# Final node phase: turning the softmax sums into per-node reciprocals with PE transposes taken straight from the accumulator, in two parts

A Trainium2 kernel in raw Bass, reviewed for correctness before it was run.

## The reference

~~~python
import numpy as np
import jax
import jax.numpy as jnp
def _softmax(x, axis=-1):
    return jax.nn.softmax(x, axis=axis)
def _gelu(x):
    return jax.nn.gelu(x, approximate=True)
def _silu(x):
    return jax.nn.silu(x)
def _sigmoid(x):
    return jax.nn.sigmoid(x)
def _layernorm(x, axis=-1, eps=1e-05):
    m = jnp.mean(x, axis=axis, keepdims=True)
    v = jnp.var(x, axis=axis, keepdims=True)
    return (x - m) / jnp.sqrt(v + eps)
def _scatter_add(tgt, idx, src, axis=0):
    return tgt.at[idx].add(src)
def _segment_sum(src, seg, n):
    return jax.ops.segment_sum(src, seg, n)
kernel_name = 'mk_gnn_resnorm_d2_gnn_r8_43d098'
def setup_inputs(seed: int=0):
    np.random.seed(seed)
    _w = jnp.asarray
    def _rec_inputs():
        import jax
        import jax.numpy as jnp
        _gk = jax.random.key(seed)
        x = -0.000202 + 1 * jax.random.normal(jax.random.fold_in(_gk, 1), (6250, 128), jnp.float32)
        src = jax.random.randint(jax.random.fold_in(_gk, 2), (100000,), 0, 6250, jnp.int32)
        dst = jnp.minimum((6250 * jax.random.uniform(jax.random.fold_in(_gk, 3), (100000,)) ** 2.0).astype(jnp.int32), 49999)
        _o = jnp.argsort(dst, stable=True)
        src = src[_o]
        dst = dst[_o]
        edge_attr_64 = 1.36993e-05 + 0.999972 * jax.random.normal(jax.random.fold_in(_gk, 12), (100000, 64), jnp.float32)
        edge_weight = jax.random.uniform(jax.random.fold_in(_gk, 13), (100000,), jnp.float32, 0.0, 1)
        return (x, src, dst, edge_attr_64, edge_weight)
    x, src, dst, edge_attr_64, edge_weight = _rec_inputs()
    def _L0_gnn_setup():
        import jax, jax.numpy as jnp
        import numpy as np
        N_NODES = 6250
        N_EDGES = 100000
        HID = 128
        key = jax.random.key(seed)
        ks = jax.random.split(key, 10)
        s_msg = 1.0 / np.sqrt(2 * HID + 1)
        s_u1 = 1.0 / np.sqrt(2 * HID)
        s_u2 = 1.0 / np.sqrt(HID)
        return {'z': jax.random.normal(ks[0], (N_NODES, HID), dtype=jnp.float32), 'edge_weight': jax.random.uniform(ks[1], (N_EDGES,), dtype=jnp.float32), 'edge_src': jax.random.randint(ks[2], (N_EDGES,), 0, N_NODES), 'edge_dst': jax.random.randint(ks[3], (N_EDGES,), 0, N_NODES), 'Wm': jax.random.normal(ks[4], (2 * HID + 1, HID), dtype=jnp.float32) * s_msg, 'bm': jax.random.normal(ks[5], (HID,), dtype=jnp.float32) * s_msg, 'W1': jax.random.normal(ks[6], (2 * HID, HID), dtype=jnp.float32) * s_u1, 'b1': jax.random.normal(ks[7], (HID,), dtype=jnp.float32) * s_u1, 'W2': jax.random.normal(ks[8], (HID, HID), dtype=jnp.float32) * s_u2, 'b2': jax.random.normal(ks[9], (HID,), dtype=jnp.float32) * s_u2}
    _L0_gnn_all = _L0_gnn_setup()
    _L0_gnn_in = {k: v for k, v in _L0_gnn_all.items() if k in ('Wm', 'bm', 'W1', 'b1', 'W2', 'b2')}
    del _L0_gnn_all
    def _L1_gnn_setup():
        import jax, jax.numpy as jnp
        import numpy as np
        N, E, D, DE, M, K = (2500, 40000, 128, 64, 3, 3)
        def _seg_softmax(x, seg, n):
            m = jax.ops.segment_max(x, seg, num_segments=n)
            e = jnp.exp(x - m[seg])
            z = jax.ops.segment_sum(e, seg, num_segments=n)
            return e / z[seg]
        key = jax.random.key(seed)
        ks = jax.random.split(key, 16)
        s = 0.05
        return {'node_features': jax.random.normal(ks[0], (N, D), jnp.float32), 'edge_features': jax.random.normal(ks[1], (E, DE), jnp.float32), 'src': jax.random.randint(ks[2], (E,), 0, N, jnp.int32), 'dst': jax.random.randint(ks[3], (E,), 0, N, jnp.int32), 'node_att_W': jax.random.normal(ks[4], (K, D, D), jnp.float32) * s, 'rel_att_W': jax.random.normal(ks[5], (M, D, D), jnp.float32) * s, 'rel_att_W1': jax.random.normal(ks[6], (M, DE, D), jnp.float32) * s, 'rel_att_b1': jax.random.normal(ks[7], (M, D), jnp.float32) * s, 'rel_att_W2': jax.random.normal(ks[8], (M, D), jnp.float32) * s, 'rel_att_b2': jax.random.normal(ks[9], (M,), jnp.float32) * s, 'node_fc_W': jax.random.normal(ks[10], (D, D), jnp.float32) * s, 'node_fc_b': jnp.zeros((D,), jnp.float32), 'edge_fc_W': jax.random.normal(ks[11], (DE, DE), jnp.float32) * s, 'edge_fc_b': jnp.zeros((DE,), jnp.float32), 'out_fc_W': jax.random.normal(ks[12], (2 * D, D), jnp.float32) * s, 'out_fc_b': jnp.zeros((D,), jnp.float32), 'gate_W': jax.random.normal(ks[13], (D, 1), jnp.float32) * s, 'gate_b': jnp.zeros((1,), jnp.float32)}
    _L1_gnn_all = _L1_gnn_setup()
    _L1_gnn_in = {k: v for k, v in _L1_gnn_all.items() if k in ('node_att_W', 'rel_att_W', 'rel_att_W1', 'rel_att_b1', 'rel_att_W2', 'rel_att_b2', 'node_fc_W', 'node_fc_b', 'edge_fc_W', 'edge_fc_b', 'out_fc_W', 'out_fc_b', 'gate_W', 'gate_b')}
    del _L1_gnn_all
    return {'x': x, 'src': src, 'dst': dst, 'edge_attr_64': edge_attr_64, 'edge_weight': edge_weight, 'L0_gnn_Wm': _L0_gnn_in['Wm'], 'L0_gnn_bm': _L0_gnn_in['bm'], 'L0_gnn_W1': _L0_gnn_in['W1'], 'L0_gnn_b1': _L0_gnn_in['b1'], 'L0_gnn_W2': _L0_gnn_in['W2'], 'L0_gnn_b2': _L0_gnn_in['b2'], 'L1_gnn_node_att_W': _L1_gnn_in['node_att_W'], 'L1_gnn_rel_att_W': _L1_gnn_in['rel_att_W'], 'L1_gnn_rel_att_W1': _L1_gnn_in['rel_att_W1'], 'L1_gnn_rel_att_b1': _L1_gnn_in['rel_att_b1'], 'L1_gnn_rel_att_W2': _L1_gnn_in['rel_att_W2'], 'L1_gnn_rel_att_b2': _L1_gnn_in['rel_att_b2'], 'L1_gnn_node_fc_W': _L1_gnn_in['node_fc_W'], 'L1_gnn_node_fc_b': _L1_gnn_in['node_fc_b'], 'L1_gnn_edge_fc_W': _L1_gnn_in['edge_fc_W'], 'L1_gnn_edge_fc_b': _L1_gnn_in['edge_fc_b'], 'L1_gnn_out_fc_W': _L1_gnn_in['out_fc_W'], 'L1_gnn_out_fc_b': _L1_gnn_in['out_fc_b'], 'L1_gnn_gate_W': _L1_gnn_in['gate_W'], 'L1_gnn_gate_b': _L1_gnn_in['gate_b']}
def reference(x, src, dst, edge_attr_64, edge_weight, L0_gnn_Wm, L0_gnn_bm, L0_gnn_W1, L0_gnn_b1, L0_gnn_W2, L0_gnn_b2, L1_gnn_node_att_W, L1_gnn_rel_att_W, L1_gnn_rel_att_W1, L1_gnn_rel_att_b1, L1_gnn_rel_att_W2, L1_gnn_rel_att_b2, L1_gnn_node_fc_W, L1_gnn_node_fc_b, L1_gnn_edge_fc_W, L1_gnn_edge_fc_b, L1_gnn_out_fc_W, L1_gnn_out_fc_b, L1_gnn_gate_W, L1_gnn_gate_b):
    import jax
    import jax.numpy as jnp
    def _L0_gnn_ref(z, edge_weight, edge_src, edge_dst, Wm, bm, W1, b1, W2, b2):
        import jax, jax.numpy as jnp
        import numpy as np
        N_NODES = 6250
        N_EDGES = 100000
        HID = 128
        n, H = z.shape
        Wd, Ws, ww = (Wm[:H], Wm[H:2 * H], Wm[2 * H])
        msgs = z[edge_dst] @ Wd + z[edge_src] @ Ws + edge_weight[:, None] * ww[None, :] + bm
        agg = jax.ops.segment_max(msgs, edge_dst, num_segments=n)
        deg = jax.ops.segment_sum(jnp.ones_like(edge_weight), edge_dst, num_segments=n)
        agg = jnp.where(deg[:, None] > 0, agg, jnp.zeros((), dtype=z.dtype))
        W1a, W1b = (W1[:H], W1[H:])
        hidden = jax.nn.relu(z @ W1a + agg @ W1b + b1)
        return hidden @ W2 + b2
    def _L1_gnn_ref(node_features, edge_features, src, dst, node_att_W, rel_att_W, rel_att_W1, rel_att_b1, rel_att_W2, rel_att_b2, node_fc_W, node_fc_b, edge_fc_W, edge_fc_b, out_fc_W, out_fc_b, gate_W, gate_b):
        import jax, jax.numpy as jnp
        import numpy as np
        N, E, D, DE, M, K = (2500, 40000, 128, 64, 3, 3)
        def _seg_softmax(x, seg, n):
            m = jax.ops.segment_max(x, seg, num_segments=n)
            e = jnp.exp(x - m[seg])
            z = jax.ops.segment_sum(e, seg, num_segments=n)
            return e / z[seg]
        n = node_features.shape[0]
        kk = node_att_W.shape[0]
        mm = rel_att_W.shape[0]
        h = node_features @ node_fc_W + node_fc_b
        he = edge_features @ edge_fc_W + edge_fc_b
        hs, hd = (h[src], h[dst])
        a = jnp.sum(hs * hd, axis=-1)
        t = jax.nn.relu(jnp.einsum('ed,mdf->emf', he, rel_att_W1) + rel_att_b1[None])
        g = jax.nn.sigmoid(jnp.einsum('emf,mf->em', t, rel_att_W2) + rel_att_b2[None])
        alpha = _seg_softmax(a, dst, n)
        beta = _seg_softmax(g, dst, n)
        s_att = jnp.einsum('ed,kdf->ef', hs, node_att_W)
        h_att = jax.ops.segment_sum(alpha[:, None] * s_att, dst, num_segments=n) / kk
        t_rel = jnp.einsum('ed,mdf->emf', hs, rel_att_W)
        msg_rel = jnp.einsum('em,emf->ef', beta, t_rel)
        h_rel = jax.ops.segment_sum(msg_rel, dst, num_segments=n) / mm
        h_red = jax.nn.relu(jnp.concatenate([h_att, h_rel], axis=-1) @ out_fc_W + out_fc_b)
        deg = jax.ops.segment_sum(jnp.ones((src.shape[0],), h.dtype), dst, num_segments=n)
        h_out = jnp.where(deg[:, None] > 0, h_red, h)
        gate = jax.nn.sigmoid(node_features @ gate_W + gate_b)
        return gate * h_out + (1.0 - gate) * node_features
    x = _layernorm(x + _L0_gnn_ref(x, edge_weight, src, dst, L0_gnn_Wm, L0_gnn_bm, L0_gnn_W1, L0_gnn_b1, L0_gnn_W2, L0_gnn_b2), axis=-1)
    x = _layernorm(x + _L1_gnn_ref(x, edge_attr_64, src, dst, L1_gnn_node_att_W, L1_gnn_rel_att_W, L1_gnn_rel_att_W1, L1_gnn_rel_att_b1, L1_gnn_rel_att_W2, L1_gnn_rel_att_b2, L1_gnn_node_fc_W, L1_gnn_node_fc_b, L1_gnn_edge_fc_W, L1_gnn_edge_fc_b, L1_gnn_out_fc_W, L1_gnn_out_fc_b, L1_gnn_gate_W, L1_gnn_gate_b), axis=-1)
    return x
_drawn_inputs = setup_inputs
def setup_inputs(seed=0):
    import zlib
    import numpy as np
    out = dict(_drawn_inputs(seed))
    spreads = {'L1_gnn_node_fc_b': (0.0, 0.8),
     'L1_gnn_edge_fc_b': (0.0, 2.0),
     'L1_gnn_out_fc_b': (0.0, 0.408)}
    factors = {'edge_attr_64': 105.953,
     'edge_weight': 8.0,
     'L1_gnn_rel_att_W': 4.132,
     'L1_gnn_rel_att_W1': 105.371,
     'L1_gnn_rel_att_b1': 200.0,
     'L1_gnn_rel_att_W2': 112.187,
     'L1_gnn_rel_att_b2': 200.0,
     'L1_gnn_edge_fc_W': 109.829,
     'L1_gnn_gate_W': 4.436}
    for name, (base, spread) in spreads.items():
        noise = np.random.default_rng([zlib.crc32(name.encode()), seed]).standard_normal(out[name].shape)
        drawn = base * np.exp(spread * noise) if base else spread * noise
        out[name] = jnp.asarray(drawn.astype(out[name].dtype))
    for name, factor in factors.items():
        out[name] = (out[name] * factor).astype(out[name].dtype)
    return out
~~~

## The kernel before

This version passed the check below.

Parts that the change does not touch are left out, as marked.

~~~python
from contextlib import ExitStack
import concourse.bass as bass
from concourse import mybir
F32 = mybir.dt.float32
I32 = mybir.dt.int32
BF16 = mybir.dt.bfloat16
F32R = mybir.dt.float32r
ALU = mybir.AluOpType
ACT = mybir.ActivationFunctionType
X = mybir.AxisListType.X
P = 128
N, E, D, DE, M = 6250, 100000, 128, 64, 3
NT = -(-E // P)
TC = -(-NT // P)
W = 32
JC = 8
JP = JC * P
GJ = 4
NG = 8
IJ = GJ * NG
TAIL = 4
NBLK = -(-N // P)
CB = 7
CN = CB * P
NCH = NBLK // CB
NP = NBLK * P
ACCW = NP + W
BIG = float(2.0 ** 100)
ROOT = float(2.0 ** 50)
PAD_DST = 8191
SRC, DST, ST, FIRST, START = 0, P, 2 * P, 3 * P, 3 * P + 1
TW = 3 * P + 8
EP = 784
EC = EP * P
PG = EP // GJ
G4 = GJ * P
EPS = 1e-5
MINIT = -(-(NT - TAIL * GJ) // IJ)
MAXIT = -(-(NT + -(-N // W) - TAIL * GJ) // IJ)
assert MAXIT * IJ + TAIL * GJ <= JP and NBLK == CB * NCH and NT < PAD_DST
GATE_BANKS = (7, 0, 1, 2, 3, 4)
class Count:
    def __init__(self, eng, sem, base=0):
        self.eng, self.sem, self.base, self.n = eng, sem, base, 0
    def add(self, ins):
        self.n += 1
        ins.then_inc(self.sem, 1)
        return self.n
    def wait(self, n=None):
        self.eng.wait_ge(self.sem, self.base + (self.n if n is None else n))
    def link(self, ins):
        self.add(ins)
        self.wait()
class Semaphores:
    def __init__(self, nc):
        self.nc, self.open, self.ended = nc, [], []
    def __call__(self, *names):
        got = [self.nc.alloc_semaphore(n) for n in names]
        self.open += got
        return got
    def kept(self, *names):
        return [self.nc.alloc_semaphore(n) for n in names]
# ... lines 63 to 65 left out
    def phase_over(self):
        for s in self.ended:
            self.nc.release_semaphore(s)
        self.open, self.ended = [], self.open
def tensors(nc, ctx):
    def sb(name, shape, dt=F32):
        return ctx.enter_context(nc.sbuf_tensor(name, shape, dt))
# ... lines 73 to 91 left out
    t["banks"] = ctx.enter_context(nc.psum_tensor("banks", [P, 8, 512], F32))
    t["psum"] = [t["banks"][:, i, :] for i in range(8)]
    return t
def region(nc, ctx, name, words):
    return Carve(ctx.enter_context(nc.sbuf_tensor(name, [P, words], F32))[:, :])
# ... lines 97 to 150 left out
def phase_tables(nc, new_sems, t, i, d, runs):
    with ExitStack() as ctx:
# ... lines 153 to 186 left out
        def _(pool):
# ... lines 188 to 206 left out
            pool.wait_ge(stt, 16)
            pool.wait_ge(ch, CH_TJ)
            for k in range(JC):
                pool.indirect_dma_start(job[:, k, :], None, d["tiles"],
# ... lines 211 to 218 left out
        def _(sp):
# ... lines 220 to 232 left out
            store_product(0)
            sp.wait_ge(ch, CH_REC)
            sp.dma_start(d["tiles"].rearrange("(c p) w -> p c w", p=P), rec).then_inc(stt, 16)
            sp.dma_start(d["gates"][NT // P * P:TC * P, :], zero[0:TC * P - NT // P * P, :]).then_inc(flat, 16)
# ... lines 237 to 241 left out
            runs.load_node_weights(sp, i)
            sp.wait_ge(ch, CH_BASE)
            sp.dma_start(d["base"].rearrange("(c p) -> c p", p=P), baseI).then_inc(flat, 16)
            for j in range(GJ):
# ... lines 246 to 249 left out
        def _(dve):
# ... lines 251 to 301 left out
            for n, dst in enumerate((t["src_col"], t["rel_col"])):
                for half in range(2):
                    dve.wait_ge(peT, 2 + 2 * n + half)
                    nc.vector.tensor_copy(dst[:, half * 512:half * 512 + 512],
                                          bank[2 + half][:, :]).then_inc(cpT, 1)
        @block.tensor
        def _(pe):
# ... lines 309 to 318 left out
            product(0)
            pe.wait_ge(ch, CH_KM)
            nc.tensor.matmul(bank[0][:, 0:TC], upper, km, start=True, stop=False)
            nc.tensor.matmul(bank[0][:, 0:TC], ones, kcum, start=False, stop=True)
            nc.tensor.matmul(bank[1][:, 0:1], ones, kall, start=True, stop=True).then_inc(peS, 1)
            pe.wait_ge(ch, CH_KM + 2)
            for k in range(TC):
                last = nc.tensor.matmul(bank[2 + k // 4][:, k % 4 * P:k % 4 * P + P],
# ... lines 327 to 329 left out
            for c in range(1, NCH):
                product(c)
            pe.wait_ge(ch, CH_TJ + 3)
            nc.tensor.matmul(bank[0][0:JC, 0:P], base, ident[:, :], start=True, stop=True).then_inc(peT, 1)
            pe.wait_ge(ch, CH_BASE)
            for n, field in enumerate((job[:, :, SRC:SRC + P], rel)):
                for half in range(2):
                    if n:
                        pe.wait_ge(cpT, 2 * n - 1 + half)
                    for k in range(4):
                        last = nc.tensor.matmul(bank[2 + half][:, k * P:(k + 1) * P], field[:, half * 4 + k, :],
# ... lines 341 to 351 left out
CH_KM = 12
CH_REC = CH_KM + 3 + 1
CH_TJ = CH_REC + 3 + 2 + JC + 1
CH_BASE = CH_TJ + 8 + 1
def group_bases(nc, ring, eng_type, q, count=GJ):
# ... lines 357 to 360 left out
    return v
def iterations(eng, t):
    return eng.value_load(t["nit"][0:1, 0:1], min_val=MINIT, max_val=MAXIT)
def iterations_but_one(eng, t):
    return eng.value_load(t["nit"][0:1, 1:2], min_val=MINIT - 1, max_val=MAXIT - 1)
def gather_rows(nc, pool, t, table, idx, rows, idx_ready, rows_used, rows_turned, gathered, after_first):
# ... lines 367 to 388 left out
RG = 6
LAG = 4
ST16 = 16
LASTST = 4
AHEAD = 3
HB = 3
LEASH = 8
NE = 8
NEC = -(-PG // NE)
UNITS = PG // 2
UC = NE // 2
assert PG == 2 * UNITS and NE == 2 * UC
MARK_AT, SEL_AT, COUNT_AT, STEP = 2, 0, 7, 2
SHIFT_AT, HAS_AT = 100, 105
PART_PE, PART_DVE, PART_STEP = 104, 108, 5
# ... lines 404 to 407 left out
def phase_runs(nc, new_sems, t, i, d, runs):
    with ExitStack() as ctx:
# ... lines 410 to 455 left out
        LASTR = 2 * EP
# ... lines 457 to 462 left out
        def _(pool):
            for g in range(AHEAD, PG):
                if g >= RG:
                    pool.wait_ge(ch, r_done(4 * (g - RG) + 3))
                if g >= LEASH + 2:
                    pool.wait_ge(dt, (g - LEASH) // 2)
# ... lines 469 to 481 left out
        def _(sp):
            sp.wait_ge(owc, 1)
            sp.dma_start(d["wout"], wout).then_inc(ows, 16)
            for b in range(EP // ST16):
                s = b % HB
                steps = ST16 if b < EP // ST16 - 1 else ST16 // LASTST
                for a in range(0, ST16, steps):
                    sp.wait_ge(ch, r_done(ST16 * b + a + steps - 1))
                    sp.dma_start(d["runs"][0:EC, :].rearrange("(p k) f -> p k f", p=P)
                                 [:, ST16 * b + a:ST16 * b + a + steps, :],
# ... lines 492 to 499 left out
        def _(pe):
# ... lines 501 to 579 left out
            for g in range(PG):
# ... lines 581 to 594 left out
                if 0 <= c < NC4 and off == 4:
                    hidden_out(c)
            pe.wait_ge(ch, LASTR)
            nc.tensor.transpose(bank[0][:, 0:P], H[:, (EP - 1) % (HB * ST16), :], ident[:, :]).then_inc(enT, 1)
            pe.wait_ge(enc, 1)
            nc.tensor.transpose(bank[1][:, 0:P], inn, ident[:, :]).then_inc(enb, 1)
        @block.scalar
        def _(act):
# ... lines 603 to 623 left out
            act.wait_ge(owp, 1)
            nc.scalar.activation(wout, bank[3][:, :], ACT.Copy, scale=1.0 / 3.0).then_inc(owc, 1)
            relus(0)
            act.wait_ge(ows, 16)
# ... lines 628 to 657 left out
        def _(dve):
# ... lines 659 to 674 left out
            dve.wait_ge(flg, 1)
            nc.vector.tensor_scalar(fixI, fixI, -1.0, None, ALU.add).then_inc(fxi, 1)
            dve.wait_ge(wld, 8 * 16)
            dve.wait_ge(pre, 1)
# ... lines 679 to 707 left out
            def step(k):
# ... lines 709 to 711 left out
                nc.vector.scalar_tensor_tensor(rows[:, s, j, :], wwb, wgt[:, k:k + 1], rows[:, s, j, :],
                                               ALU.mult, ALU.add).then_inc(ch, 1)
            def run(k):
                s, j = k // GJ % RG, k % GJ
                if k % ST16 == 0 and k >= HB * ST16:
                    b = k // ST16
                    dve.wait_ge(hst[b % HB], 16 * (b // HB))
                dve.wait_ge(ch, 2 * k + 1)
                n = HB * ST16
                nc.vector.scalar_tensor_tensor(H[:, k % n, :], H[:, (k - 1) % n, :], rst[:, k:k + 1], rows[:, s, j, :],
                                               ALU.add, ALU.max).then_inc(ch, 1)
            def mark_owner(b):
                if b >= 2:
# ... lines 725 to 778 left out
            dve.wait_ge(enb, 1)
            nc.vector.tensor_tensor(fixed, fixrows, bank[1][:, 0:P], ALU.max).then_inc(fxd, 1)
def hold(eng):
    eng.nop(nofuse=True)
def blocks_view(bank, a, z):
    return bank[:, 0:(z - a) * P].rearrange("p (b f) -> p b f", f=P)
def phase_nodes0(nc, new_sems, t, i, d):
    with ExitStack() as ctx:
# ... lines 787 to 812 left out
        OUT = [bank[3], bank[7]]
        H = banks[:, 5:7, 0:2 * (P + 1)].rearrange("p a (b f) -> p a b f", f=P + 1)
# ... lines 815 to 818 left out
        def _(sp):
# ... lines 820 to 826 left out
            def store_x1(c):
                z, n = widths(c)
                sp.wait_ge(ln, c + 1)
                sp.dma_start(d["x1"][c, :, 0:n], x1[c % 2][:, 0:z, :].rearrange("p b f -> p (b f)")).then_inc(x1s[c % 2], 16)
            for c in range(NC4 + 3):
# ... lines 832 to 850 left out
        def _(pe):
# ... lines 852 to 860 left out
            def hidden(c):
                z, n = widths(c)
                pe.wait_ge(erc, c + 1)
                if c:
                    pe.wait_ge(mx, c)
                nc.tensor.matmul(bank[2][:, 0:n], w1b, aggT[c % 2][:, 0:n], start=True, stop=True).then_inc(p1, 1)
            def out(c):
                z, n = widths(c)
                pe.wait_ge(mx, c + 1)
                if c >= 2:
                    pe.wait_ge(va, c - 1)
                for k in range(z):
                    last = nc.tensor.matmul(OUT[c % 2][:, k * P:(k + 1) * P], hid[c % 2][:, k * P:(k + 1) * P], w2,
                                            start=True, stop=True)
                last.then_inc(p2, 1)
            def turn_x1(c):
                z, n = widths(c)
                pe.wait_ge(ln, c + 1)
                if c:
                    pe.wait_ge(xtc, c)
# ... lines 881 to 897 left out
            for n in range(-3, NC4 + 2):
# ... lines 899 to 908 left out
                if n == NC4 - 2:
                    pe.wait_ge(jgs, 16 * JC)
                    pe.wait_ge(mx, NC4)
                    turn_gates(0, 1, 2)
                if n == NC4 - 1:
                    pe.wait_ge(va, NC4)
                    turn_gates(3, 7)
            pe.wait_ge(xtc, NC4)
            turn_gates(4)
        @block.scalar
        def _(act):
            act.wait_ge(wld, 5 * 16)
            act.wait_ge(st, 1)
            def copy_rows(c):
                z, n = widths(c)
# ... lines 924 to 927 left out
            def square_root(c):
                z, n = widths(c)
                act.wait_ge(ask, c + 1)
                nc.scalar.activation(std[c % 2][:, 0:z], mv[c % 2][:, 0:z, 1], ACT.Sqrt, bias=eps).then_inc(root, 1)
            def norm(c):
                z, n = widths(c)
# ... lines 934 to 937 left out
                for k in range(z):
                    last = nc.scalar.activation(x1[c % 2][:, k, :], v[c % 2][:, k, :], ACT.Identity,
                                                bias=nmean[c % 2][:, k:k + 1], scale=std[c % 2][:, k:k + 1])
                last.then_inc(ln, 1)
            def copy_x1(c):
                z, n = widths(c)
# ... lines 944 to 954 left out
        def _(dve):
            c_ = Count(dve, ch)
            nc.vector.memset(eps, EPS).then_inc(st, 1)
            nc.vector.memset(t["hT"][:, NP:ACCW], 0.0).then_inc(st, 1)
            nc.vector.memset(t["acc"][:, 2:5, :].rearrange("p a b -> p (a b)")[:, (JC * M + NBLK) * P:3 * ACCW], 0.0
                             ).then_inc(st, 1)
            dve.wait_ge(wld, 5 * 16)
            def bound_hidden(c):
# ... lines 963 to 966 left out
                nc.vector.tensor_tensor(hid[c % 2][:, 0:n], bank[2][:, 0:n], negH1[:, c * G4:c * G4 + n], ALU.max
                                        ).then_inc(mx, 1)
            def stats_of(c):
                z, n = widths(c)
                dve.wait_ge(p2, c + 1)
                if c >= 2:
                    dve.wait_ge(ln, c - 1)
                nc.vector.tensor_tensor(v[c % 2][:, 0:z, :], blocks_view(OUT[c % 2], 0, z), xb[:, 4 * c:4 * c + z, :],
                                        ALU.add).then_inc(va, 1)
                dve.wait_ge(va, c + 1)
                for k in range(z):
                    c_.add(nc.vector.bn_stats(stats[c % 2][:, k, :], v[c % 2][:, k, :]))
                c_.wait()
                for k in range(z):
                    last = nc.vector.bn_aggr(mv[c % 2][:, k, :], stats[c % 2][:, k, :])
                last.then_inc(ask, 1)
            def shift(c):
                z, n = widths(c)
                dve.wait_ge(root, c + 1)
                c_.link(nc.vector.reciprocal(std[c % 2][:, 0:z], std[c % 2][:, 0:z]))
                nc.vector.scalar_tensor_tensor(nmean[c % 2][:, 0:z], mv[c % 2][:, 0:z, 0], -1.0, std[c % 2][:, 0:z],
# ... lines 988 to 1017 left out
def phase_edges(nc, new_sems, t, i, d):
    with ExitStack() as ctx:
# ... lines 1020 to 1050 left out
        TURNED, SCORES, WEIGHTS, BOUNDS = bank[0], bank[1], bank[2], bank[3]
        ident, pick = t["ident"], t["pick"]
        acc = t["acc"]
        U = [bank[k].rearrange("p (k j w) -> p k j w", k=4, j=GJ) for k in (4, 6)]
        Z = [bank[k][:, 0:P] for k in (5, 7)]
        UZ = [banks[:, k:k + 2, :].rearrange("p b n -> p (b n)")[:, 0:5 * P]
              .rearrange("p (k j w) -> p k j w", k=5, j=GJ) for k in (4, 6)]
        block = ctx.enter_context(nc.Block())
        CREDIT = NG
        LEAD = 4
        half = NG // 2
        assert TAIL == half
        def over_groups(eng, body):
            for q in range(-LEAD, 0):
                body(0, q, NG)
# ... lines 1066 to 1082 left out
        def _(sp):
# ... lines 1084 to 1088 left out
            def load_rel(it, h):
                sp.wait_ge(rf, it * NG + (half * (h + 1) - NG + CREDIT))
                hold(sp)
                sp.dma_start(relr[:, half * h:half * (h + 1), :].rearrange("p s e -> p (s e)"),
                             d["rel"][:, bass.ds(it * (NG * P) + half * h * P, half * P)].unsqueeze(1)
                             .to_broadcast([GJ, W, half * P])).then_inc(rl[h], 16)
            def load_bases(it, k):
                sp.wait_ge(ad, it * (NG * GJ) + (2 * (k + 1) - NG + CREDIT) * GJ)
# ... lines 1097 to 1107 left out
            load_bases(nit, 1)
            sp.wait_ge(rl[0], nit * 16 + 16)
            sp.wait_ge(rl[1], nit * 16)
            for k in range(NG // 2):
                sp.wait_ge(bl[k], nit * 16 + (16 if k < TAIL // 2 else 0))
# ... lines 1113 to 1119 left out
        def _(pe):
# ... lines 1121 to 1150 left out
            def turn_weights(it, q):
                pe.wait_ge(ex, it * NG + (q + 1 + CREDIT))
                pe.wait_ge(wt, it * NG + (q - 1 + 1 + CREDIT))
                nc.tensor.transpose(WEIGHTS[:, 0:P], PT[q % 2], ident[:, :]).then_inc(pt, 1)
            def sums(it, q):
                s = q % NG
                pe.wait_ge(wt, it * NG + (q + 1 + CREDIT))
# ... lines 1158 to 1179 left out
        def _(act):
# ... lines 1181 to 1195 left out
            def copy_rows(it, q):
                act.wait_ge(tp, it * NG + (q + 1 + CREDIT))
                act.wait_ge(sT, it * NG + (q - 2 + 1 + CREDIT))
                nc.scalar.activation(hs[q % 2], TURNED, ACT.Copy, scale=-1.0).then_inc(hc, 1)
            def windows(it, q):
                act.wait_ge(bl[q % NG // 2], it * 16 + 16 * lap(q))
# ... lines 1202 to 1214 left out
            def rescale(it, q):
# ... lines 1216 to 1220 left out
                w = acc[0:1, 4, bass.ds(base[0], 1)]
                nc.scalar.activation(w, w, ACT.Copy, scale=fac[q % 4][0:1, :]).then_inc(res, 1)
                w = acc[:, 0, bass.ds(base[0], 1)]
                nc.scalar.activation(w, w, ACT.Copy, scale=fac[q % 4]).then_inc(res, 1)
            def penalty(it, q):
                s = q % NG
                act.wait_ge(rl[s // (NG // 2)], it * 16 + 16 * lap(q))
                act.wait_ge(mn, it * NG + (q - 2 + 1 + CREDIT))
                nc.scalar.activation(pen[q % 2], relr[:, s, :], ACT.Square, bias=wneg, scale=ROOT).then_inc(pn, 1)
            def copy_weights(it, q):
                act.wait_ge(pt, it * NG + (q + 1 + CREDIT))
# ... lines 1232 to 1234 left out
            def weigh(it, q):
                act.wait_ge(rf, it * NG + (q + 1 + CREDIT))
                act.wait_ge(pt, it * NG + (q - 2 + 1 + CREDIT))
                nc.scalar.activation(PT[q % 2], low[q % 2], ACT.Exp, bias=ref[q % 2], scale=-1.0).then_inc(ex, 1)
                act.wait_ge(lkp, it * NG + (q + 1))
                nc.scalar.activation(rp[q % 2], lnk[q % 2][:, 0:1], ACT.Identity, bias=vals[(q - 1) % 2][:, 7:8]
# ... lines 1241 to 1259 left out
        def _(dve):
# ... lines 1261 to 1268 left out
            c.link(nc.vector.tensor_copy(jcol, wI[:, 1:2]))
            c.link(nc.vector.tensor_scalar(blk, t["iota_r"][:, 0:GJ], jcol, None, ALU.is_equal))
            for s in range(2):
                c.add(nc.vector.scalar_tensor_tensor(sel[s][:, 0:8:2], wcol.to_broadcast([P, GJ]), 0.0, blk,
                                                     ALU.is_equal, ALU.mult))
                c.add(nc.vector.memset(sel[s][:, 8:9], 1.0))
            c.link(nc.vector.tensor_scalar(wneg, wcol, -ROOT, None, ALU.mult))
            nc.vector.memset(acc[:, 0:2, :], 0.0).then_inc(zero, 1)
            nc.vector.memset(acc[:, 2:5, :].rearrange("p a b -> p (a b)")[:, 0:(JC * M + NBLK) * P], 0.0
                             ).then_inc(zero, 1)
            dve.wait_ge(zero, 2)
# ... lines 1280 to 1289 left out
            def picks(it, q):
                s = q % NG
                dve.wait_ge(rl[s // (NG // 2)], it * 16 + 16 * lap(q))
                dve.wait_ge(vv, it * NG + (q - 2 + 1 + CREDIT))
                nc.vector.scalar_tensor_tensor(sel[q % 2][:, 1:9:2], relr[:, s, P - 1:P].to_broadcast([P, GJ]), wcol,
# ... lines 1295 to 1305 left out
            PER = 3
# ... lines 1307 to 1313 left out
                cc.add(nc.vector.tensor_scalar(selpen[a], sel[a], -BIG, BIG, ALU.mult, ALU.add))
                cc.link(nc.vector.tensor_tensor_scan(fwd, lnk[a][:, 0:8], BOUNDS[:, 0:8], vals[b][:, 7:8],
                                                     ALU.add, ALU.min))
                cc.link(nc.vector.tensor_tensor_scan(vals[a][:, 0:8][:, ::-1], lnk[a][:, 1:9][:, ::-1],
                                                     fwd[:, ::-1], BIG, ALU.add, ALU.min))
                hold(dve)
                nc.vector.tensor_tensor_reduce(selpen[a], vals[a], selpen[a], 1.0, BIG * 0.5, ALU.add, ALU.min,
                                               ref[a]).then_inc(rf, 1)
            two_bases = []
            def add_windows(it, q):
                if q % 2 == 0:
                    dve.wait_ge(bl[q % NG // 2], it * 16 + 16 * lap(q))
                    hold(dve)
                    two_bases[:] = group_bases(nc, bases, mybir.EngineType.DVE, q, 2 * GJ)
                base = two_bases[q % 2 * GJ:(q % 2 + 1) * GJ]
                at = it * (NG * GJ) + (q + CREDIT) * GJ
                dve.wait_ge(res, it * (2 * NG) + 2 * (q + 1))
                dve.wait_ge(ug, it * NG + (q + 1 + CREDIT))
                for j in range(GJ):
                    if j:
                        dve.wait_ge(ad, at + j)
                    w = acc[:, :, bass.ds(base[j], W)]
                    nc.vector.tensor_tensor(w, w, UZ[q % 2][:, :, j, :], ALU.add).then_inc(ad, 1)
            def next_indices(it, q):
                s = q % NG * GJ
                for k in range(half):
                    dve.wait_ge(gat[q % NG + k], it * 64 + 64 * lap(q))
                hold(dve)
                nc.vector.tensor_copy(idx[:, s:s + half * GJ],
                                      t["src_col"][:, bass.ds(it * IJ + (q * GJ + IJ), half * GJ)]).then_inc(idxr, half)
            def group(it, q, end):
                if 0 <= q + 3 < end:
                    lowest(it, q + 3)
                    picks(it, q + 3)
                if 0 <= q + 1 < end:
                    gate_weights(it, q + 1)
                if 0 <= q + 2 < end:
                    references(it, q + 2)
                if q % half == 0 and 0 <= q < end - NG:
                    next_indices(it, q)
                if q >= 0:
                    add_windows(it, q)
            over_groups(dve, group)
def phase_nodes1(nc, new_sems, t, i, d, out):
    with ExitStack() as ctx:
        (zl, zt, zr, gs, cf, pr, sa, bb, bi, pm, rl, hm, va, ask, root, ln, xm, mx, st, half, ch) = new_sems(*["g_" + n for n in (
            "sums_loaded", "sums_turned", "sums_inverted", "gate", "coefficients", "products",
            "scaled", "bias_added", "scaled_joined", "products_joined", "relu_done", "h_scaled", "rest_added", "root_asked",
            "root_done", "normed", "x1_scaled", "mixed", "eps", "third_joined", "chain")])
        hl = new_sems(*[f"g_h_loaded{s}" for s in range(3)])
        ost = new_sems("g_even_stored", "g_odd_stored")
        ca = region(nc, ctx, "g_region", 7000)
        K = 1 + M
        w, ob, gb = t["wout"], t["outb"], t["gb"]
        eps = ca(1)
        gate, cu, chh, cx = (ca(NBLK) for _ in range(4))
        zrow = [ca(P) for _ in range(2)]
        rz = ca(K * NBLK).rearrange("p (k b) -> p k b", k=K)
        cb = Carve(t["hT"][:, :])
        v3 = lambda ap: ap.rearrange("p (b f) -> p b f", f=P)
        h, x1 = ([v3(cb(G4)) for _ in range(3)] for _ in range(2))
        sA, sB, r, v = ([v3(ca(G4)) for _ in range(2)] for _ in range(4))
        y = [v3(cb(G4)) for _ in range(2)]
        stats = [ca(4 * 6).rearrange("p (b s) -> p b s", b=4) for _ in range(2)]
        mv = [ca(4 * 2).rearrange("p (b s) -> p b s", b=4) for _ in range(2)]
        std = [ca(4) for _ in range(2)]
        bank = t["psum"]
        ident = t["ident"]
        acc = t["acc"]
        block = ctx.enter_context(nc.Block())
        rows_of = lambda ap, c, z: ap[c * G4:c * G4 + z * P, :].rearrange("(b p) f -> p b f", p=P)
        col = lambda ap, c, z: ap[:, 4 * c:4 * c + z].unsqueeze(2).to_broadcast([P, z, P])
        def bank_of(c, b, k):
            return bank[c % 2 * 4 + b][:, k * P:(k + 1) * P]
        def load_sums(eng, k):
            eng.dma_start(zrow[k // 2][k % 2 * NBLK:(k % 2 + 1) * NBLK, :],
                          acc[k:k + 1, 4, 0:NP].rearrange("p (b e) -> p b e", e=P)).then_inc(zl, 16)
        @block.sync
        def _(sp):
            load_sums(sp, 0)
            load_sums(sp, 1)
            def load(c):
                z, n = widths(c)
                if c >= 3:
                    sp.wait_ge(va, c - 2)
                sp.dma_start(h[c % 3][:, 0:z, :], rows_of(d["h"], c, z)).then_inc(hl[c % 3], 16)
                sp.dma_start(x1[c % 3][:, 0:z, :].rearrange("p b f -> p (b f)"), d["x1"][c, :, 0:n]).then_inc(hl[c % 3], 16)
            for c in range(3):
                load(c)
            for c in range(NC4):
                z, n = widths(c)
                if c + 3 < NC4:
                    load(c + 3)
                sp.wait_ge(ln, c + 1)
                sp.dma_start(rows_of(out, c, z), y[c % 2][:, 0:z, :]).then_inc(ost[c % 2], 16)
            for s in range(2):
                sp.wait_ge(ost[s], 16 * len(range(s, NC4, 2)))
        @block.gpsimd
        def _(pool):
            pool.wait_ge(cf, 1)
            for n in range(-2, NC4 - 1):
                if n + 1 >= 0:
                    c, s = n + 1, (n + 1) % 3
                    z, _ = widths(c)
                    pool.wait_ge(hl[s], 32 * (c // 3 + 1))
                    nc.gpsimd.tensor_tensor(x1[s][:, 0:z, :], x1[s][:, 0:z, :], col(cx, c, z), ALU.mult).then_inc(xm, 1)
                if n + 2 < NC4:
                    c = n + 2
                    z, _ = widths(c)
                    pool.wait_ge(sa, c + 1)
                    nc.gpsimd.tensor_tensor(sB[c % 2][:, 0:z, :], sB[c % 2][:, 0:z, :],
                                            ob.unsqueeze(1).to_broadcast([P, z, P]), ALU.add).then_inc(bb, 1)
                    pool.wait_ge(bb, c + 1)
                    nc.gpsimd.tensor_tensor(sB[c % 2][:, 0:z, :], sB[c % 2][:, 0:z, :], sA[c % 2][:, 0:z, :], ALU.add
                                            ).then_inc(bi, 1)
                if n + 1 >= 0:
                    c, s = n + 1, (n + 1) % 3
                    z, _ = widths(c)
                    pool.wait_ge(xm, c + 1)
                    pool.wait_ge(hm, c + 1)
                    nc.gpsimd.tensor_tensor(h[s][:, 0:z, :], h[s][:, 0:z, :], x1[s][:, 0:z, :], ALU.add).then_inc(mx, 1)
        @block.tensor
        def _(pe):
            def products(c):
                z, n = widths(c)
                if c == 1:
                    pe.wait_ge(zr, 1)
                if c >= 2:
                    pe.wait_ge(pm, c - 1)
                for b in range(z):
                    blk = slice((4 * c + b) * P, (4 * c + b + 1) * P)
                    for k in range(K):
                        last = nc.tensor.matmul(bank_of(c, b, k), acc[:, k, blk], w[:, k * P:(k + 1) * P],
                                                start=True, stop=True)
                last.then_inc(pr, 1)
            products(0)
            pe.wait_ge(zl, 16 * K)
            for s in range(2):
                last = nc.tensor.transpose(bank[7][:, s * 2 * NBLK:(s + 1) * 2 * NBLK], zrow[s][0:2 * NBLK, :],
                                           ident[0:2 * NBLK, 0:2 * NBLK])
            last.then_inc(zt, 1)
            for c in range(1, NC4):
                products(c)
        @block.scalar
        def _(act):
            load_sums(act, 2)
            load_sums(act, 3)
            nc.scalar.activation(gate, t["gate_n"][:, :], ACT.Sigmoid, bias=gb).then_inc(gs, 1)
            act.wait_ge(st, 1)
            def scale(c):
                z, n = widths(c)
                act.wait_ge(pr, c + 1)
                act.wait_ge(zr, min(c + 1, 2))
                if c >= 2:
                    act.wait_ge(rl, c - 1)
                for b in range(z):
                    for k, to in ((0, sA), (1, sB)):
                        last = nc.scalar.activation(to[c % 2][:, b, :], bank_of(c, b, k), ACT.Copy,
                                                    scale=rz[:, k, 4 * c + b:4 * c + b + 1])
                last.then_inc(sa, 1)
            def scale_h(c):
                z, n = widths(c)
                s = c % 3
                act.wait_ge(cf, 1)
                act.wait_ge(hl[s], 32 * (c // 3 + 1))
                for b in range(z):
                    last = nc.scalar.activation(h[s][:, b, :], h[s][:, b, :], ACT.Copy, scale=chh[:, 4 * c + b:4 * c + b + 1])
                last.then_inc(hm, 1)
            def relu(c):
                z, n = widths(c)
                act.wait_ge(pm, c + 1)
                if c >= 2:
                    act.wait_ge(va, c - 1)
                for k in range(z):
                    last = nc.scalar.activation(r[c % 2][:, k, :], sA[c % 2][:, k, :], ACT.Relu,
                                                scale=cu[:, 4 * c + k:4 * c + k + 1])
                last.then_inc(rl, 1)
            def square_root(c):
                z, n = widths(c)
                act.wait_ge(ask, c + 1)
                nc.scalar.activation(std[c % 2][:, 0:z], mv[c % 2][:, 0:z, 1], ACT.Sqrt, bias=eps).then_inc(root, 1)
            for n in range(-2, NC4 + 1):
                if 0 <= n - 1 < NC4:
                    square_root(n - 1)
                if n + 2 < NC4:
                    scale(n + 2)
                if 0 <= n + 1 < NC4:
                    scale_h(n + 1)
                    relu(n + 1)
        @block.vector
        def _(dve):
            c_ = Count(dve, ch)
            nc.vector.memset(eps, EPS).then_inc(st, 1)
            dve.wait_ge(zt, 1)
            c_.link(nc.vector.tensor_scalar(rz, bank[7][:, 0:K * NBLK].rearrange("p (k b) -> p k b", k=K), 0.5, None,
                                            ALU.max))
            nc.vector.reciprocal(rz[:, :, 0:4], rz[:, :, 0:4]).then_inc(zr, 1)
            nc.vector.reciprocal(rz[:, :, 4:NBLK], rz[:, :, 4:NBLK]).then_inc(zr, 1)
            dve.wait_ge(gs, 1)
            c_.link(nc.vector.tensor_tensor(cu, gate, t["has_n"][:, :], ALU.mult))
            c_.add(nc.vector.tensor_tensor(chh, gate, cu, ALU.subtract))
            c_.add(nc.vector.tensor_scalar(cx, gate, -1.0, 2.0, ALU.mult, ALU.add))
            c_.wait()
            nc.vector.memset(stats[0][:, 0, :], 0.0).then_inc(cf, 1)
            dve.wait_ge(zr, 2)
            h_ = Count(dve, half)
            def join(c):
                z, n = widths(c)
                dve.wait_ge(bi, c + 1)
                done = []
                for b in range(z):
                    done.append(h_.add(nc.vector.scalar_tensor_tensor(
                        sB[c % 2][:, b, :], bank_of(c, b, 2), rz[:, 2, 4 * c + b:4 * c + b + 1], sB[c % 2][:, b, :],
                        ALU.mult, ALU.add)))
                for b in range(z):
                    h_.wait(done[b])
                    last = nc.vector.scalar_tensor_tensor(
                        sA[c % 2][:, b, :], bank_of(c, b, 3), rz[:, 3, 4 * c + b:4 * c + b + 1], sB[c % 2][:, b, :],
                        ALU.mult, ALU.add)
                last.then_inc(pm, 1)
            def stats_of(c):
                z, n = widths(c)
                dve.wait_ge(rl, c + 1)
                dve.wait_ge(mx, c + 1)
                if c >= 2:
                    dve.wait_ge(ln, c - 1)
                nc.vector.tensor_tensor(v[c % 2][:, 0:z, :], r[c % 2][:, 0:z, :], h[c % 3][:, 0:z, :], ALU.add
                                        ).then_inc(va, 1)
                dve.wait_ge(va, c + 1)
                for k in range(z):
                    c_.add(nc.vector.bn_stats(stats[c % 2][:, k, :], v[c % 2][:, k, :]))
                c_.wait()
                for k in range(z):
                    last = nc.vector.bn_aggr(mv[c % 2][:, k, :], stats[c % 2][:, k, :])
                last.then_inc(ask, 1)
            def norm(c):
                z, n = widths(c)
                dve.wait_ge(root, c + 1)
                c_.link(nc.vector.reciprocal(std[c % 2][:, 0:z], std[c % 2][:, 0:z]))
                if c >= 2:
                    dve.wait_ge(ost[c % 2], 16 * (c // 2))
                for k in range(z):
                    last = nc.vector.tensor_scalar(y[c % 2][:, k, :], v[c % 2][:, k, :], mv[c % 2][:, k, 0:1],
                                                   std[c % 2][:, k:k + 1], ALU.subtract, ALU.mult)
                last.then_inc(ln, 1)
            for n in range(-1, NC4 + 1):
                if 0 <= n + 1 < NC4:
                    join(n + 1)
                if 0 <= n < NC4:
                    stats_of(n)
                if 0 <= n - 1 < NC4:
                    norm(n - 1)
def build(nc, i, out):
    def dram(name, shape, dt=F32):
        return nc.dram_tensor("d_" + name, shape, dt).ap()
    d = dict(tiles=dram("tiles", [TC * P, TW]), B=dram("src_product", [NP, P]),
             runs=dram("runs", [EC + 1, P]),
             base=dram("base", [JP], I32), gates=dram("gates", [JP, M * P]),
             wout=dram("wout", [P, (1 + M) * P]),
             x1=dram("x1", [NC4, P, G4]), h=dram("h", [NP, P]), rel=dram("rel", [GJ, JP * P // GJ]), link=dram("link", [2 * JP], BF16))
    new_sems = Semaphores(nc)
    with ExitStack() as ctx:
        t = tensors(nc, ctx)
# ... lines 1577 to 1587 left out
def kernel(x, src, dst, edge_attr_64, edge_weight, L0_gnn_Wm, L0_gnn_bm, L0_gnn_W1, L0_gnn_b1, L0_gnn_W2, L0_gnn_b2,
# ... lines 1589 to 1599 left out
    arrays = dict(
        dst=np.concatenate([np.full(1, -1, i32), a(dst), np.full(pad + 1, PAD_DST, i32)]),
        src=np.concatenate([a(src), np.zeros(pad, i32)]),
        w=np.concatenate([a(edge_weight), np.zeros(pad, f32)]),
        xT=a(np.concatenate([a(x), np.zeros((NP - N, D), f32)]).T),
        xrow=a(np.concatenate([a(x), np.zeros((NP - N, D), f32)]).reshape(NBLK, P, D).transpose(1, 0, 2).reshape(P, NBLK * D)),
        ea8=a(ea.reshape(NEC, UC, 2, G4, DE).transpose(0, 2, 4, 1, 3).reshape(NEC, P, UC * G4)),
        Wm=a(L0_gnn_Wm), bm=col(L0_gnn_bm), ww=a(L0_gnn_Wm)[2 * D], W1=a(L0_gnn_W1), b1=col(L0_gnn_b1), W2=a(L0_gnn_W2), b2v=a(L0_gnn_b2),
# ... lines 1608 to 1614 left out
    i = {k: nc.dram_tensor(k, v.shape, mybir.dt.from_np(v.dtype), kind="ExternalInput").ap() for k, v in arrays.items()}
    out = nc.dram_tensor("out", [NP, D], F32, kind="ExternalOutput").ap()
# ... lines 1617 to 1620 left out
~~~

## The change

The four rows of softmax sums sit on partitions 0 to 3 of plane 4 of `acc`. The change drops the four DMAs that gathered them into `zrow` and transposes each 128-node block directly, `[4, 128]` to `[128, 4]`, into bank 7. The first four blocks are turned before `products(0)` and the other 45 after it, so the vector engine can invert the first chunk's sums early and the scalar engine can start scaling sooner. `rz` becomes block-major to match the new column order.

~~~diff
--- before.py
+++ after.py
@@ -1355,10 +1355,10 @@
                     add_windows(it, q)
             over_groups(dve, group)
 def phase_nodes1(nc, new_sems, t, i, d, out):
     with ExitStack() as ctx:
-        (zl, zt, zr, gs, cf, pr, sa, bb, bi, pm, rl, hm, va, ask, root, ln, xm, mx, st, half, ch) = new_sems(*["g_" + n for n in (
-            "sums_loaded", "sums_turned", "sums_inverted", "gate", "coefficients", "products",
+        (zt, zr, gs, cf, pr, sa, bb, bi, pm, rl, hm, va, ask, root, ln, xm, mx, st, half, ch) = new_sems(*["g_" + n for n in (
+            "sums_turned", "sums_inverted", "gate", "coefficients", "products",
             "scaled", "bias_added", "scaled_joined", "products_joined", "relu_done", "h_scaled", "rest_added", "root_asked",
             "root_done", "normed", "x1_scaled", "mixed", "eps", "third_joined", "chain")])
         hl = new_sems(*[f"g_h_loaded{s}" for s in range(3)])
         ost = new_sems("g_even_stored", "g_odd_stored")
@@ -1366,10 +1366,9 @@
         K = 1 + M
         w, ob, gb = t["wout"], t["outb"], t["gb"]
         eps = ca(1)
         gate, cu, chh, cx = (ca(NBLK) for _ in range(4))
-        zrow = [ca(P) for _ in range(2)]
-        rz = ca(K * NBLK).rearrange("p (k b) -> p k b", k=K)
+        rz = ca(K * NBLK).rearrange("p (b k) -> p b k", k=K)
         cb = Carve(t["hT"][:, :])
         v3 = lambda ap: ap.rearrange("p (b f) -> p b f", f=P)
         h, x1 = ([v3(cb(G4)) for _ in range(3)] for _ in range(2))
         sA, sB, r, v = ([v3(ca(G4)) for _ in range(2)] for _ in range(4))
@@ -1384,15 +1383,10 @@
         rows_of = lambda ap, c, z: ap[c * G4:c * G4 + z * P, :].rearrange("(b p) f -> p b f", p=P)
         col = lambda ap, c, z: ap[:, 4 * c:4 * c + z].unsqueeze(2).to_broadcast([P, z, P])
         def bank_of(c, b, k):
             return bank[c % 2 * 4 + b][:, k * P:(k + 1) * P]
-        def load_sums(eng, k):
-            eng.dma_start(zrow[k // 2][k % 2 * NBLK:(k % 2 + 1) * NBLK, :],
-                          acc[k:k + 1, 4, 0:NP].rearrange("p (b e) -> p b e", e=P)).then_inc(zl, 16)
         @block.sync
         def _(sp):
-            load_sums(sp, 0)
-            load_sums(sp, 1)
             def load(c):
                 z, n = widths(c)
                 if c >= 3:
                     sp.wait_ge(va, c - 2)
@@ -1436,29 +1430,28 @@
         def _(pe):
             def products(c):
                 z, n = widths(c)
                 if c == 1:
-                    pe.wait_ge(zr, 1)
+                    pe.wait_ge(zr, 2)
                 if c >= 2:
                     pe.wait_ge(pm, c - 1)
                 for b in range(z):
                     blk = slice((4 * c + b) * P, (4 * c + b + 1) * P)
                     for k in range(K):
                         last = nc.tensor.matmul(bank_of(c, b, k), acc[:, k, blk], w[:, k * P:(k + 1) * P],
                                                 start=True, stop=True)
                 last.then_inc(pr, 1)
+            def turn_sums(a, z):
+                for b in range(a, z):
+                    last = nc.tensor.transpose(bank[7][:, K * b:K * (b + 1)], acc[0:K, 4, b * P:(b + 1) * P], ident[0:K, 0:K])
+                last.then_inc(zt, 1)
+            turn_sums(0, 4)
             products(0)
-            pe.wait_ge(zl, 16 * K)
-            for s in range(2):
-                last = nc.tensor.transpose(bank[7][:, s * 2 * NBLK:(s + 1) * 2 * NBLK], zrow[s][0:2 * NBLK, :],
-                                           ident[0:2 * NBLK, 0:2 * NBLK])
-            last.then_inc(zt, 1)
+            turn_sums(4, NBLK)
             for c in range(1, NC4):
                 products(c)
         @block.scalar
         def _(act):
-            load_sums(act, 2)
-            load_sums(act, 3)
             nc.scalar.activation(gate, t["gate_n"][:, :], ACT.Sigmoid, bias=gb).then_inc(gs, 1)
             act.wait_ge(st, 1)
             def scale(c):
                 z, n = widths(c)
@@ -1468,9 +1461,9 @@
                     act.wait_ge(rl, c - 1)
                 for b in range(z):
                     for k, to in ((0, sA), (1, sB)):
                         last = nc.scalar.activation(to[c % 2][:, b, :], bank_of(c, b, k), ACT.Copy,
-                                                    scale=rz[:, k, 4 * c + b:4 * c + b + 1])
+                                                    scale=rz[:, 4 * c + b, k:k + 1])
                 last.then_inc(sa, 1)
             def scale_h(c):
                 z, n = widths(c)
                 s = c % 3
@@ -1504,32 +1497,34 @@
         def _(dve):
             c_ = Count(dve, ch)
             nc.vector.memset(eps, EPS).then_inc(st, 1)
             dve.wait_ge(zt, 1)
-            c_.link(nc.vector.tensor_scalar(rz, bank[7][:, 0:K * NBLK].rearrange("p (k b) -> p k b", k=K), 0.5, None,
-                                            ALU.max))
-            nc.vector.reciprocal(rz[:, :, 0:4], rz[:, :, 0:4]).then_inc(zr, 1)
-            nc.vector.reciprocal(rz[:, :, 4:NBLK], rz[:, :, 4:NBLK]).then_inc(zr, 1)
+            sums = bank[7][:, 0:K * NBLK].rearrange("p (b k) -> p b k", k=K)
+            c_.link(nc.vector.tensor_scalar(rz[:, 0:4, :], sums[:, 0:4, :], 0.5, None, ALU.max))
+            nc.vector.reciprocal(rz[:, 0:4, :], rz[:, 0:4, :]).then_inc(zr, 1)
             dve.wait_ge(gs, 1)
             c_.link(nc.vector.tensor_tensor(cu, gate, t["has_n"][:, :], ALU.mult))
             c_.add(nc.vector.tensor_tensor(chh, gate, cu, ALU.subtract))
             c_.add(nc.vector.tensor_scalar(cx, gate, -1.0, 2.0, ALU.mult, ALU.add))
             c_.wait()
             nc.vector.memset(stats[0][:, 0, :], 0.0).then_inc(cf, 1)
+            dve.wait_ge(zt, 2)
+            c_.link(nc.vector.tensor_scalar(rz[:, 4:NBLK, :], sums[:, 4:NBLK, :], 0.5, None, ALU.max))
+            nc.vector.reciprocal(rz[:, 4:NBLK, :], rz[:, 4:NBLK, :]).then_inc(zr, 1)
             dve.wait_ge(zr, 2)
             h_ = Count(dve, half)
             def join(c):
                 z, n = widths(c)
                 dve.wait_ge(bi, c + 1)
                 done = []
                 for b in range(z):
                     done.append(h_.add(nc.vector.scalar_tensor_tensor(
-                        sB[c % 2][:, b, :], bank_of(c, b, 2), rz[:, 2, 4 * c + b:4 * c + b + 1], sB[c % 2][:, b, :],
+                        sB[c % 2][:, b, :], bank_of(c, b, 2), rz[:, 4 * c + b, 2:3], sB[c % 2][:, b, :],
                         ALU.mult, ALU.add)))
                 for b in range(z):
                     h_.wait(done[b])
                     last = nc.vector.scalar_tensor_tensor(
-                        sA[c % 2][:, b, :], bank_of(c, b, 3), rz[:, 3, 4 * c + b:4 * c + b + 1], sB[c % 2][:, b, :],
+                        sA[c % 2][:, b, :], bank_of(c, b, 3), rz[:, 4 * c + b, 3:4], sB[c % 2][:, b, :],
                         ALU.mult, ALU.add)
                 last.then_inc(pm, 1)
             def stats_of(c):
                 z, n = widths(c)
~~~

## The check

The check is the build for the chip, then a run in the instruction-level simulator with its race detector on. The run must end, and the outputs must be finite and agree with the reference within bounds. The ways it can end:

A. it passes
B. a data race: two accesses to the same memory (SBUF, PSUM or DRAM) that nothing orders, a PSUM bank conflict among them
C. a semaphore race: a wait that different increments can meet, or an increment or clear that is not ordered with a wait and can change what the wait sees
D. deadlock or hang: instructions wait on each other for ever, whether the build finds the cycle, the simulator stops, or the run times out
E. NaN or inf turns up in an output or on the way
F. wrong values: finite, but they differ from the reference by more than the check allows
G. a read of memory that was never written or still holds another tile's data, or an access out of bounds
H. the build refuses the kernel: no space, an operand or instruction that the hardware rules do not allow, or a check of the builder such as low-precision accumulation
I. the chip stops the program with an error

## The review, before the run

**Layout and shapes.** `NBLK` is 49 and `K` is 4, so the turned sums fill columns 0 to 195 of bank 7, well inside 512. Block b gives column `K*b+k`, on partition e, from `acc[k, 4, b*P+e]`. Both `rz` and `sums` use `"p (b k) -> p b k"`. All readers changed consistently: `rz[:, 4 * c + b, k:k + 1]`, `[..., 2:3]` and `[..., 3:4]`. The transpose takes a `[4,128]` input, `ident[0:K, 0:K]` and a `[128,4]` output, which agrees. Safe.

**Source data.** `acc[0:K, 4, ...]` holds the same bytes that the removed DMAs read. `products(0)` already read `acc` at the start of this block with no wait, in the version that passed. The earlier start of the transposes therefore relies on the same block boundary. The final `add_windows` both reads bank 7 and writes `acc`, so bank 7 is free by then too. Safe.

**Semaphore lists.** Removing `zl` and `"sums_loaded"` leaves 20 names for 20 variables. No wait on `zl` remains. Safe.

**Counts.**
- `zt` gets one increment per `turn_sums`, two in all, both from PE in order. DVE waits for 1 and then 2.
- `zr` gets two increments, both from DVE. `scale(0)` needs 1, later scales need 2, and `products(1)` needs 2.
- The second `turn_sums` waits on nothing, so `zt` reaches 2 and DVE reaches `zr` 2. There is no cycle.
- On `ch`, the links run 1, 2, then adds 3 and 4, then link 5. Each wait matches the running count.

**`rz` in SBUF.** The first half is columns 0 to 15 and the second is 16 to 195. ACT may read the first half while DVE writes the second, and they do not overlap. Each reciprocal follows a linked `tensor_scalar`. Safe.

**Bank 7 against `products(1)`.** Chunk 1 writes banks 4 to 7. PE now waits `pe.wait_ge(zr, 2)`, which follows both DVE reads of bank 7. Safe, and raising the wait from 1 was necessary.

**Written bits.** Each transpose may clear the bits of the whole bank, but the data stays and nothing accumulates on it. The old code also put two transposes in one bank. Values are unaffected.

**Bank 7 between the two parts.** This place deserves the least trust.
- PE runs `turn_sums(0, 4)`, `products(0)`, then `turn_sums(4, NBLK)`, with no wait between them.
- DVE runs `dve.wait_ge(zt, 1)` and then `tensor_scalar(rz[:, 0:4, :], sums[:, 0:4, :], ...)`, which reads bank 7, columns 0 to 15, all 128 partitions.
- The second part writes bank 7, columns 16 to 195, again on all 128 partitions.
- `zt` 1 puts the DVE read after the first part. Nothing puts it before the second. The first `zr` increment would prove that read finished, but PE waits on `zr` only inside `products(1)`, after the second part has been issued.

The columns are disjoint, so the bytes are right. However, the Trainium skill's PSUM page says collisions go by bank and 32-partition quadrant, disjoint columns included, and that the hardware does not arbitrate. The 16 matmuls of `products(0)` probably give DVE time to finish first, but that is timing and not an order.

Elsewhere the visible code keeps a bank to one engine at a time, as in the `va` and `mx` waits before `turn_gates`. The old code turned everything, then DVE read, then PE waited on `zr`. A `pe.wait_ge(zr, 1)` before `turn_sums(4, NBLK)`, or a different bank for the second part, would close this.

**What could make it pass.** A detector that compares only byte ranges, or only simulated times, would see no conflict.

**Numerics.** The clamp at 0.5, the reciprocal and the fp32 transposes are the same as before.

Chances: A 0.25, B 0.66, C 0.02, D 0.01, E 0.01, F 0.02, G 0.01, H 0.02, I 0.00.

Forecast: B

## The result

The version failed with a data race.

~~~text
PsumBankConflict: PSUM bank conflict (core 0): PE WRITE(banks) and the earlier DVE READ(banks) both use PSUM bank 7, partitions 0-31, and nothing orders them: the earlier instruction is DVE instruction #4871 and engine PE is only synchronized with DVE instructions through #4869. Two engines may not access one 2048-byte PSUM bank within the same 32-partition quadrant at the same time, reads included and whether or not their bytes overlap (here partitions 0-127 on DVE and 0-127 on PE): the bank is one single-ported RAM per partition and the hardware does not arbitrate. On trn2 the NEFF runs to completion and NRT reports TRAINIUM_NC_ERROR_TYPE_PSUM_COLLISION (NRT_EXEC_COMPLETED_WITH_ERR, code 1004), a colliding read can return corrupted data and a colliding Activation or DVE write is mostly dropped; measured for every pairing of a PE write, an Activation read or write and a DVE read or write in one block, clean across quadrants and across banks. Order the two with a semaphore wait, or put them on different banks. (neuron-cc's scheduler fences such pairs, in a pass concourse does not run; Tile serializes the accesses to each PSUM bank.)
Prior Instruction I-16602 : DVE TensorScalarPtr wait:S[g_sums_turned]>=1 out=[dt.float32@g_region_set+197:[[7000, 128], [1, 16]]] in=[dt.float32@banks_set+3584:[[4096, 128], [1, 16]], 0.5] op0=AluOpType.max reverse0=False op1=AluOpType.bypass reverse1=False apply_transpose=False is_tensor_scalar_addr=False is_scalar_tensor_tensor=False is_tensor_tensor_scan=False negate_second_output=False  update:S[g_chain]++1
Current Instruction I-16048 :  PE Matmult out=[dt.float32@banks_set+3600:[[4096, 128], [1, 4]]] in=[dt.float32@shift_ident_set+1:[[129, 4], [1, 4]], dt.float32@acc_set+25728:[[31520, 4], [1, 128]]] start_tensor_calc=True stop_tensor_calc=True is_transpose=True tile_size=(32, 128) tile_position=(0, 0) 
  F
~~~

## The repair

A later version passed the same check. Against the failing version:

~~~diff
--- before.py
+++ after.py
@@ -1434,25 +1434,25 @@
                     pe.wait_ge(zr, 2)
                 if c >= 2:
                     pe.wait_ge(pm, c - 1)
                 for b in range(z):
                     blk = slice((4 * c + b) * P, (4 * c + b + 1) * P)
                     for k in range(K):
                         last = nc.tensor.matmul(bank_of(c, b, k), acc[:, k, blk], w[:, k * P:(k + 1) * P],
                                                 start=True, stop=True)
                 last.then_inc(pr, 1)
-            def turn_sums(a, z):
+            def turn_sums(to, a, z):
                 for b in range(a, z):
-                    last = nc.tensor.transpose(bank[7][:, K * b:K * (b + 1)], acc[0:K, 4, b * P:(b + 1) * P], ident[0:K, 0:K])
+                    last = nc.tensor.transpose(to[:, K * b:K * (b + 1)], acc[0:K, 4, b * P:(b + 1) * P], ident[0:K, 0:K])
                 last.then_inc(zt, 1)
-            turn_sums(0, 4)
+            turn_sums(bank[6], 0, 4)
             products(0)
-            turn_sums(4, NBLK)
+            turn_sums(bank[7], 4, NBLK)
             for c in range(1, NC4):
                 products(c)
         @block.scalar
         def _(act):
             nc.scalar.activation(gate, t["gate_n"][:, :], ACT.Sigmoid, bias=gb).then_inc(gs, 1)
             act.wait_ge(st, 1)
             def scale(c):
                 z, n = widths(c)
                 act.wait_ge(pr, c + 1)
@@ -1492,29 +1492,29 @@
                     scale(n + 2)
                 if 0 <= n + 1 < NC4:
                     scale_h(n + 1)
                     relu(n + 1)
         @block.vector
         def _(dve):
             c_ = Count(dve, ch)
             nc.vector.memset(eps, EPS).then_inc(st, 1)
             dve.wait_ge(zt, 1)
-            sums = bank[7][:, 0:K * NBLK].rearrange("p (b k) -> p b k", k=K)
-            c_.link(nc.vector.tensor_scalar(rz[:, 0:4, :], sums[:, 0:4, :], 0.5, None, ALU.max))
+            sums = [bank[n][:, 0:K * NBLK].rearrange("p (b k) -> p b k", k=K) for n in (6, 7)]
+            c_.link(nc.vector.tensor_scalar(rz[:, 0:4, :], sums[0][:, 0:4, :], 0.5, None, ALU.max))
             nc.vector.reciprocal(rz[:, 0:4, :], rz[:, 0:4, :]).then_inc(zr, 1)
             dve.wait_ge(gs, 1)
             c_.link(nc.vector.tensor_tensor(cu, gate, t["has_n"][:, :], ALU.mult))
             c_.add(nc.vector.tensor_tensor(chh, gate, cu, ALU.subtract))
             c_.add(nc.vector.tensor_scalar(cx, gate, -1.0, 2.0, ALU.mult, ALU.add))
             c_.wait()
             nc.vector.memset(stats[0][:, 0, :], 0.0).then_inc(cf, 1)
             dve.wait_ge(zt, 2)
-            c_.link(nc.vector.tensor_scalar(rz[:, 4:NBLK, :], sums[:, 4:NBLK, :], 0.5, None, ALU.max))
+            c_.link(nc.vector.tensor_scalar(rz[:, 4:NBLK, :], sums[1][:, 4:NBLK, :], 0.5, None, ALU.max))
             nc.vector.reciprocal(rz[:, 4:NBLK, :], rz[:, 4:NBLK, :]).then_inc(zr, 1)
             dve.wait_ge(zr, 2)
             h_ = Count(dve, half)
             def join(c):
                 z, n = widths(c)
                 dve.wait_ge(bi, c + 1)
                 done = []
                 for b in range(z):
                     done.append(h_.add(nc.vector.scalar_tensor_tensor(
~~~

## Which parts matter

Each of these was run through the same check:

- only the part of the repair at lines 1443 to 1449 (from `def turn_sums(a, z):`) of the failing version: failed with a data race, as before
- only the part of the repair at lines 1511 to 1511 (from `c_.link(nc.vector.tensor_scalar(rz[:, 4:NBLK, :], sums[:, 4:NBLK, :], `) of the failing version: was refused by the build ("IndexError: too many indices for AP: access pattern is 2-dimensional, but 3 were indexed /   line 1612, in kernel: build(nc, i, out) /   line 1582, in build: phase_nodes1(nc, new_sems, t, i, d, out)")
- the repair without its part at lines 1443 to 1449 (from `def turn_sums(a, z):`) of the failing version: gave wrong values ("output 0 (6250, 128): relative error 3.248e-01 (under 2e-2 is asked for); farthest at (217, 86): 3.8537590503692627 for -1.576399803161621")
- the repair without its part at lines 1501 to 1502 (from `sums = bank[7][:, 0:K * NBLK].rearrange("p (b k) -> p b k", k=K)`) of the failing version: was refused by the build ("IndexError: too many indices for AP: access pattern is 2-dimensional, but 3 were indexed /   line 1612, in kernel: build(nc, i, out) /   line 1582, in build: phase_nodes1(nc, new_sems, t, i, d, out)")

## Why

The fault is one PSUM bank shared by two parts of the turn, with an order in one direction only. PE's program runs `turn_sums(0, 4)`, then `products(0)`, then `turn_sums(4, NBLK)`. Both turns write `bank[7][:, K * b:K * (b + 1)]`, and PE has no wait between them.

DVE executes `dve.wait_ge(zt, 1)` and then reads the first part with `nc.vector.tensor_scalar(rz[:, 0:4, :], sums[:, 0:4, :], 0.5, None, ALU.max)`. The first `zt` increment orders that read after the first turn. Nothing orders it before the second turn. The first `zr` increment would prove the read finished, but PE waits on `zr` only in `products(1)`, with `pe.wait_ge(zr, 2)`, after the second turn has been issued.

The message matches this arithmetic:

- The DVE instruction is the one with `wait:S[g_sums_turned]>=1`. It reads 16 words from `banks_set+3584`, which is 7 × 512, so columns 0 to 15 of bank 7 (blocks 0 to 3).
- The PE instruction is a transpose writing 4 words at `banks_set+3600`. That is column 16 of the same bank, which is `K * b` for b = 4, the first block of the second turn.

The bytes do not overlap. The conflict is on the bank and quadrant, and the message says so. It also says PE is synchronized with DVE only through #4869, while the read is #4871.

The repair sends the first turn to `bank[6]` with `turn_sums(bank[6], 0, 4)` and leaves the second in `bank[7]`. `sums` becomes a pair, and the early read uses `sums[0]`. DVE can then read bank 6 while PE writes bank 7. DVE reads bank 7 only after `dve.wait_ge(zt, 2)`, behind the last write of the second turn. `products(1)`, which writes banks 4 to 7, waits for `zr` 2, behind both reads. `products(0)` writes only banks 0 to 3. On banks 6 and 7 no two engines are left unordered, so this is a cure and not a silencing. It adds no wait and keeps the overlap that the change was made for.

The runs of parts show how the pieces combine:

- The PE part alone still failed with a data race. The first turn moved, but the early DVE read stayed on bank 7, which the second turn still writes.
- The repair without the PE part gave wrong values. The early read moved to bank 6, so no race was reported, but bank 6 never received the first four blocks' sums. The farthest element is in row 217, inside the 512 nodes of those blocks.
- The two runs that had the `sums[1]` line without the new definition of `sums` were refused with an IndexError, because `sums` was still a single access pattern. They show that the second use cannot take its new form without the new definition, and nothing about the race.

So moving the read removes the conflict, and moving the writes keeps the data right. The line that reads `sums[1]` only follows the new form of `sums`; its bank does not change.

A `pe.wait_ge(zr, 1)` before `turn_sums(4, NBLK)` would also order the two. It waits on DVE work that needs only the first turn, so no cycle is visible. It is not run, and it would hold PE for DVE. How close the two accesses come in time is not settled by anything shown.

## On a chip

It could do harm: the Trainium skill's PSUM page records that a PE write and a VectorE read in one bank and quadrant collide even on disjoint columns, that the run ends with error 1004, and that the read can return wrong data. Here that could spoil reciprocals of the first 512 nodes. Whether the read really overlaps the second turn, or finishes while the matmuls of `products(0)` run, is not shown.

## The review in hindsight

The review forecast B and named the exact pair. The deciding step was to treat each direction as its own question: "`zt` 1 puts the DVE read after the first part. Nothing puts it before the second." It then found that PE's next wait on `zr` lies inside `products(1)`, and it did not accept disjoint columns as a defence because collisions go by bank and quadrant. It also declined to count the time spent in `products(0)` as an order.

Of its two suggested fixes, a different bank for one of the parts is what the repair does, with the first part moved instead of the second. The `pe.wait_ge(zr, 1)` remains not run.

One supporting argument is loose. The review backs the safety of the transposes' source by saying that `products(0)` already read `acc` with no wait, but those matmuls read planes 0 to 3, while the sums lie in plane 4. The block boundary it also relies on covers both, so the verdict there stands.

## What to carry to other kernels

When one PSUM fill is split so that a consumer can start on the first part, check the reverse order too: what keeps the producer's second part away from the bank until the consumer's read is done. Disjoint columns do not help, since the check and the Trainium skill's PSUM page both count by bank and 32-partition quadrant, reads included. Giving each part its own bank keeps the overlap, but the writer and the reader must move together: here moving only the writes left the race, and moving only the reads gave wrong values.
